# A change to a kernel

A Trainium2 kernel in raw Bass. Each change is traced through the code before it is run; then its result is given, and at the end why.

## The inputs

From the reference program:

~~~python
kernel_name = 'mk_gps_d2_gnn_r16_015d8a'
~~~

The reference program's inputs, by name, type and shape:

~~~text
x: float32 [6250, 256]
src: int32 [100000]
dst: int32 [100000]
edge_weight: float32 [100000]
L0_gnn_W1: float32 [256, 512]
L0_gnn_b1: float32 [512]
L0_gnn_W2: float32 [512, 256]
L0_gnn_b2: float32 [256]
L0_mix_Wq: float32 [256, 256]
L0_mix_Wk: float32 [256, 256]
L0_mix_Wv: float32 [256, 256]
L0_mix_Wm: float32 [256, 256]
L0_mix_W1: float32 [512, 512]
L0_mix_W2: float32 [512, 256]
L0_mix_g1: float32 [256]
L0_mix_b1: float32 [256]
L0_mix_g2: float32 [256]
L0_mix_b2: float32 [256]
L0_ffn_router_w: float32 [32, 256]
L0_ffn_router_b: float32 [32]
L0_ffn_W1: float32 [32, 256, 64]
L0_ffn_b1: float32 [32, 64]
L0_ffn_W2: float32 [32, 64, 256]
L0_ffn_b2: float32 [32, 256]
L1_gnn_weight: float32 [256, 256]
L1_mix_Wq: float32 [4, 256, 256]
L1_mix_Wk: float32 [4, 256, 256]
L1_mix_Wv: float32 [4, 256, 256]
L1_mix_Wo: float32 [4, 256, 256]
L1_mix_bo: float32 [4, 256]
L1_mix_ln1_g: float32 [4, 256]
L1_mix_ln1_b: float32 [4, 256]
L1_mix_W1: float32 [4, 256, 1024]
L1_mix_b1: float32 [4, 1024]
L1_mix_W2: float32 [4, 1024, 256]
L1_mix_b2: float32 [4, 256]
L1_mix_ln2_g: float32 [4, 256]
L1_mix_ln2_b: float32 [4, 256]
L1_ffn_router_w1: float32 [256, 128]
L1_ffn_router_b1: float32 [128]
L1_ffn_router_w2: float32 [128, 6]
L1_ffn_router_b2: float32 [6]
L1_ffn_expert_w1: float32 [6, 256, 256]
L1_ffn_expert_b1: float32 [6, 256]
L1_ffn_expert_w2: float32 [6, 256, 256]
L1_ffn_expert_b2: float32 [6, 256]
L1_ffn_expert_w3: float32 [6, 256, 256]
L1_ffn_expert_b3: float32 [6, 256]
~~~

## The kernel

This version passes the check below. Parts that the changes do not touch are left out, as marked.

~~~python
from contextlib import ExitStack
import concourse.bass as bass
from concourse import mybir
from concourse.alu_op_type import AluOpType as ALU
F32 = mybir.dt.float32
BF16 = mybir.dt.bfloat16
I32 = mybir.dt.int32
U32 = mybir.dt.uint32
ACT = mybir.ActivationFunctionType
AX = mybir.AxisListType
N, D, E = 6250, 256, 100000
T = 125
NT = N // T
CH = 2 * T
NC = N // CH
NP = (NC + 1) // 2
P = 128
# ... lines 18 to 26 left out
NEXP, HEXP = 32, 64
NEXP1 = 6
EPS = 1e-5
ATT_EPS = 1e-6
SCALE = DH ** -0.25
# ... lines 32 to 37 left out
RING = 8
# ... lines 39 to 55 left out
PHASES = ["A0", "B0"] + [x for n in range(LAYERS) for x in (f"A1.{n}", f"B1.{n}")]
# ... lines 57 to 61 left out
def named(now, *names):
    return [(x, now) for x in names]
# ... lines 64 to 68 left out
C0_DVE = (named(1, "h") + named(-1, "x2", "nstats", "nmean", *["n" + x for x in RSQRT], "xn", "pstats", "pmean", "ptake")
          + named(1, "x1", "stats", "mean", *RSQRT, "z", "logit", "max", "arg", "argf", "one", "oneT", "mask"))
# ... lines 71 to 87 stand in the diff
          + named(1, "zT.0", "zT.1") + named(0, "qexp.0", "qexp.1"))
A1_DVE = (named(0, "kmax.0", "kmax.1", "runmax", "negmax", "drop") + named(1, "z.0", "z.1")
          + named(0, "qmax.0", "qmax.1", "keep", "qsub.0", "qsub.1", "qsum.0", "qsum.1", "qrec.0", "qrec.1",
                  "q.0", "q.1", "ctx"))
def slots_of(j):
    return () if not 0 <= j < NP else (0, 1) if 4 * j + 2 < NT else (0,)
def len_of(j):
    return len(slots_of(j))
class Steps:
    def __init__(self, sem, names, total=NC, base=0):
        self.sem, self.count, self.made = sem, {}, base
# ... lines 99 to 104 left out
        self.last = n
    def done(self, name, j):
        return self.sem, self.count[name, j]
    def add(self, name, j):
        self.made += 1
        assert self.count[name, j] == self.made, (name, j)
        return self.sem, 1
# ... lines 112 to 134 left out
        self.sem, self.base, self.names, self.ahead = sem, {}, {}, {}
        self.phase, self.next, self.begun = None, 0, 0
        at = 0
# ... lines 138 to 144 left out
    def done(self, phase, stage, i, s=1):
        names, early = self.names[phase], self.ahead[phase]
        if stage in early:
            if first(i):
                return self.sem, self.base[phase] + 2 * early.index(stage) + s + 1
            i = i - 1
        at = self.base[phase] + 2 * len(early) + 2 * names.index(stage) + s + 1
        return self.sem, i * (2 * len(names)) + at
    def add(self, phase, stage, slots, s=None):
        names, early = self.names[phase], self.ahead[phase]
        n = 2 if s is None else 3 - len(slots)
        if self.phase != phase:
            self.phase, self.next, self.begun = phase, 0, 0
        if self.begun < 2 * len(early):
            assert early[self.begun // 2] == stage, stage
            self.begun += n
            return self.sem, n
        skipped = 0
        if stage not in early and len(slots) == 1:
            while names[self.next // 2] in early:
                self.next += 2
                skipped += 2
        assert names[self.next // 2] == stage and (self.next % 2 if s else not self.next % 2), stage
        self.next += n
        if stage not in early and len(slots) == 1 and set(names[self.next // 2:]) <= set(early):
            skipped += 2 * len(names) - self.next
            self.next = 2 * len(names)
        self.next %= 2 * len(names)
        return self.sem, n + skipped
# ... lines 174 to 178 left out
    def done(self, phase, i, s):
        before = self.phases.index(phase) * (NP - s)
        return self.sems[s], 16 * i + 16 * (before + 1)
# ... lines 182 to 216 left out
def build(nc, a, out):
    ctx = ExitStack()
    with ctx:
        def sb(name, shape, dt=F32):
            return ctx.enter_context(nc.sbuf_tensor("sb_" + name, shape, dt))
        def sem(name):
            return ctx.enter_context(nc.semaphore(name))
# ... lines 224 to 231 stand in the diff
            return x.rearrange("(t p) n -> p t n", p=T)
        state_all = sb("STATE", [128, NT * (D + 1)])
        free_all = sb("FREE", [128, NT * (D + 1)])
        SUM = [x[0:T, :].rearrange("p (t n) -> p t n", n=D + 1) for x in (state_all, free_all)]
        XM = SUM[0][:, :, 0:D]
        MVA = sb("MVA", [T, NT, 2])
        work = {n: sb("work_" + n, [128, 2, 512]) for n in ("XC", "ZT", "QT", "KT", "TM", "FT", "QF")}
        VT = sb("VT", [T, 2, 2, 2, 129])
        HT = sb("HT", [128, 2, 8, CH])
        W0 = sb("W0", [128, 2048])
        W1 = sb("W1", [128, 4096])
        rows = sb("rows", [128, RING, D + 1])
# ... lines 244 to 249 left out
        ident = sb("ident", [128, 128])
        ones = sb("ones", [128, 128])
        lower = sb("lower", [128, 128])
        blocks = sb("blocks", [128, 128])
        iota_t = sb("iota_t", [128, T])
        iota_b = sb("iota_b", [P, NT])
        iota32 = sb("iota32", [T, NEXP])
        iota_p = sb("iota_p", [128, 1])
# ... lines 258 to 262 left out
        STAT, MV = sb("STAT", [T, 2, 2, 6]), sb("MV", [T, 2, 2, 2])
        RV, RY, RT = (sb(n, [T, 2, 2]) for n in ("RV", "RY", "RT"))
        DN = sb("DN", [T, 2, 16])
        KM = sb("KM", [128, 2, 2])
        NM, NEG, AL, RUN = (sb(n, [128, 2]) for n in ("NM", "NEG", "AL", "RUN"))
        LG, OH = sb("LG", [T, 2, 2, NEXP]), sb("OH", [T, 2, 2, NEXP])
        MX, IXF = sb("MX", [T, 2, 2, 8]), sb("IXF", [T, 2, 2, 8])
        IX = sb("IX", [T, 2, 2, 8], U32)
        LM, GD, GA, GB = (sb(n, [T, 2, 2]) for n in ("LM", "GD", "GA", "GB"))
# ... lines 272 to 279 left out
        col_at, at = {}, 0
# ... lines 281 to 290 left out
        def tok(b, s):
            return b[0:T, s, :].rearrange("p (t n) -> p t n", t=2)
        def feat(b, s):
            return b[:, s, 0:2 * CH].rearrange("p (k n) -> p k n", k=2)
        XC, ZT, QT, KT, TM = ([tok(work[n], s) for s in range(2)] for n in ("XC", "ZT", "QT", "KT", "TM"))
        ZB = [tok(work["TM"], s) for s in range(2)]
        FT, QF, PF = ([feat(work[n], s) for s in range(2)] for n in ("FT", "QF", "XC"))
# ... lines 298 to 303 left out
        bank = [ctx.enter_context(nc.psum_tensor(f"bank{n}", [128, 512], F32)) for n in range(8)]
        PA, PB, PC = ([bank[3 * s + n] for s in range(2)] for n in range(3))
        PSUMS = bank[6:8]
        def ptok(b):
            return b[0:T, :].rearrange("p (t n) -> p t n", t=2)
        def pfeat(b):
            return b[:, 0:2 * CH].rearrange("p (k n) -> p k n", k=2)
# ... lines 311 to 332 left out
        vector_rows, router_rows = HT[0:n_cols, 1, 0, 0:128], HT[0:NEXP, 1, 2:4, 0:128]
        w0_router = sb("w0_router", [128, 2, NEXP])
# ... lines 335 to 355 stand in the diff
        LG4, MX4, IX4, STAT4, MV4 = (x[:, :, :, :].rearrange("p s t e -> p (s t) e") for x in (LG, MX, IX, STAT, MV))
        LM4, GD4, GA4, RV4, RY4, RT4 = (four(x) for x in (LM, GD, GA, RV, RY, RT))
        pad_from, pad_at = (carve(2 * NEXP1).rearrange("p (h e) -> p h e", h=2) for _ in range(2))
        pad_rows = carve(2 * NEXP1).bitcast(U32).rearrange("p (h e) -> p h e", h=2)
        tilesT, beganT, endedT = (carve(1, 8) for _ in range(3))
# ... lines 361 to 380 stand in the diff
        pos = [xs(3).bitcast(U32), free_all[:, 8192:8192 + EC].bitcast(U32)]
        rec = [xs(4, 2), free_all[:, 8192 + EC:8192 + 3 * EC]]
# ... lines 383 to 392 left out
        def transfers(name, phases):
            return Transfers([sem(f"{name}_{s}") for s in range(2)], phases)
# ... lines 395 to 406 left out
        c1_pe, c1_act, c1_dve = (Steps(sem(f"c1_{n}"), names, NP)
                                 for n, names in (("pe", C1_PE), ("act", C1_ACT), ("dve", C1_DVE)))
        x_pe, x_act, x_dve = (Steps(sem(f"expert_{n}"), names, NX)
# ... lines 410 to 425 stand in the diff
        for made_so_far, name, names in ((a1_pe, "pe", A1_PE), (a1_act, "act", A1_ACT), (a1_dve, "dve", A1_DVE)):
            a1_sem = sem("a1_" + name)
            for n in range(LAYERS):
                made_so_far.append(Steps(a1_sem, names, NP, made_so_far[-1].last if n else 0))
        norm_step = sem("norm_step")
        xn0_loaded, r_loaded, x2_stored, xn1_stored = ([sem(f"{n}_{s}") for s in range(2)] for n in
# ... lines 432 to 434 left out
        weights_loaded = {p: sem("weights_" + p.replace(".", "_")) for p in PHASES}
        weights_loaded["C0a"], weights_loaded["C0b"] = sem("weights_C0a"), sem("weights_C0b")
        for n in ("gnn1", "exp_up", "exp_rest"):
            weights_loaded[n] = sem("weights_" + n)
        weight_loads = {}
# ... lines 440 to 461 left out
        def wait(engine, mark):
            engine.wait_ge(*mark)
        def hold(engine):
            engine.nop(nofuse=True)
# ... lines 466 to 513 left out
        CHUNKS = ((slice(0, FIRST_COLUMNS), slice(FIRST_COLUMNS, EC)), (slice(0, EC),))
# ... lines 515 to 520 left out
        def _(sp):
            def load(phase, *moves):
                for dst, source in moves:
                    sp.dma_start(dst, source).then_inc(weights_loaded[phase], 16)
                weight_loads[phase] = 16 * len(moves)
# ... lines 526 to 599 left out
            exp_up = a["L0_ffn_W1"].rearrange("e (k p) h -> p k e h", p=128)
# ... lines 601 to 637 left out
            for n in range(LAYERS):
# ... lines 639 to 654 left out
                def load_b1(i, slots, phase=f"B1.{n}"):
# ... lines 656 to 660 left out
                    if phase == f"B1.{LAYERS - 1}":
                        for s in slots:
                            if not first(i):
                                wait(sp, dve_done.done(phase, "xa", i - 1, s))
                            sp.dma_start(XC[s], tiles(x2_d)[:, bass.ds(4 * i + 2 * s, 2), :]).then_inc(x2_read.sems[s], 16)
                pairs_late(sp, load_b1, load_for_next)
            enter_c1(sp)
            def expert(m, e):
                return w1_exp[m][:, e, :, :], byk(a[f"L1_ffn_expert_w{m + 1}"][e])
# ... lines 670 to 679 stand in the diff
                    load_xn1(j + 1, s)
# ... lines 681 to 687 stand in the diff
            wait(sp, c1_dve.end())
            wait(sp, c1_pe.end())
            def by_tile(x):
                return x.rearrange("(t p u) n -> p t (u n)", p=128, u=2)
            def load_tile(t):
                at = sp.value_load(in_of[0:1, t:t + 1], min_val=0, max_val=NEXP1 * CAP_TILES - 1)
                sp.dma_start(XB[t % XRING].rearrange("p u n -> p (u n)").rearrange("p (t n) -> p t n", t=1),
                             by_tile(zs_d)[:, bass.ds(at, 1), :]).then_inc(tile_loaded[t % XRING], 16)
# ... lines 696 to 715 stand in the diff
                ins.then_inc(consts_made, 1)
            def select_where(m, compare, fill, base_, pattern, mult):
# ... lines 718 to 760 left out
            def gather(e, table, t):
                pool.wait_ge(row_free, e * NS + t + 1)
                nc.gpsimd.indirect_dma_start(
                    out=rows[:, t % RING, 0:D], out_offset=None, in_=table,
                    in_offset=bass.IndirectOffsetOnAxis(
# ... lines 766 to 797 left out
            nc.gpsimd.memset(free_all[0:T, :], 0.0).then_inc(sums_zeroed, 1)
# ... lines 799 to 804 left out
            for j in range(NP):
                wait(pool, c1_dve.done("index", j))
                hold(pool)
                for n in range(2 * len_of(j)):
# ... lines 809 to 815 stand in the diff
                for e in range(NEXP1):
# ... lines 817 to 836 stand in the diff
                return nc.scalar.activation(dst, source, func, **k)
            act.wait_ge(consts_turned, 1)
            move(cols[:], PC[0][:, 0:n_cols]).then_inc(consts_turned, 1)
            move(w0_router[:], PC[0][:, 128:128 + 2 * NEXP].rearrange("p (k e) -> p k e", k=2)).then_inc(consts_turned, 1)
            act.wait_ge(consts_turned, 3)
            act.wait_ge(consts_made, 19)
            def body_a0(i, slots):
                for s in slots:
# ... lines 845 to 847 left out
                    move(FT[s], pfeat(PA[s])).then_inc(*act_done.add("A0", "zT", slots, s))
# ... lines 849 to 853 left out
                for name, x in (("k", KT), ("q", QT)):
                    for s in slots:
                        wait(act, dve_done.done("A0", name + "min", i, s))
                        move(x[s], x[s], ACT.Exp).then_inc(*act_done.add("A0", name + "exp", slots, s))
            pairs(act, body_a0)
            def make_context(phase):
# ... lines 860 to 863 left out
                else:
                    n = int(phase[3:])
                    for f in range(2):
                        ins = move(GH[:, f, :], PA[0][:, D * f:D * f + D], ACT.Identity,
                                   bias=col("ln1_b", 2 * n + f), scale=col("ln1_g", 2 * n + f))
# ... lines 869 to 873 left out
            def body_b0(i, slots):
# ... lines 875 to 877 left out
                for s in slots:
                    wait(act, pe_done.done("B0", "mT", i, s))
                    for k in range(2):
                        ins = move(QF[s][:, k, :], pfeat(PA[s])[:, k, :], ACT.Identity,
                                   bias=col("b1", k), scale=col("g1", k))
# ... lines 883 to 890 left out
            def body_c0(j):
                c = j + 1
                def relu_up(p):
                    if 0 <= j < NC:
                        wait(act, c0_pe.done(f"h{p}", j))
                        for b in range(2):
                            ins = move(HT[:, j % 2, (2 * p + b) % 4, :], pfeat(PB[p % 2])[:, b, :], ACT.Relu,
                                       bias=col("exp_b1", 2 * p + b))
# ... lines 899 to 903 left out
                def relu_gnn(h):
                    if 0 <= c < NC:
                        wait(act, c0_pe.done(f"a{h}", c))
                        for b in range(2):
                            ins = move(HT[:, c % 2, 4 + 2 * h + b, :], pfeat(PC[1 - h])[:, b, :], ACT.Relu,
                                       bias=col("gnn_b1", 2 * h + b))
# ... lines 910 to 924 left out
            for n in range(LAYERS):
                def body_a1(j, n=n, phase=f"A1.{n}"):
# ... lines 927 to 942 left out
                    for s in slots_of(j + 1):
                        wait(act, a1_pe[n].done(f"zT.{s}", j + 1))
                        for k in range(2):
                            ins = move(FT[s][:, k, :], pfeat(PSUMS[s])[:, k, :], ACT.Identity,
                                       bias=col("ln1_b", 2 * n + k), scale=col("ln1_g", 2 * n + k))
# ... lines 948 to 956 left out
                def body_b1(i, slots, phase=f"B1.{n}", n=n):
                    for s in slots:
                        wait(act, pe_done.done(phase, "zT", i, s))
                        for k in range(2):
                            ins = move(FT[s][:, k, :], pfeat(PB[s])[:, k, :], ACT.Identity,
                                       bias=col("ln2_b", 2 * n + k), scale=col("ln2_g", 2 * n + k))
                        ins.then_inc(*act_done.add(phase, "zT", slots, s))
                    for p in range(4):
                        for s in slots:
                            wait(act, pe_done.done(phase, f"h{p}", i, s))
                            for b in range(2):
                                ins = move(HT[:, s, 2 * p + b, :], pfeat((PB, PC)[p % 2][s])[:, b, :], ACT.Gelu,
                                           bias=col("up_b", 8 * n + 2 * p + b))
# ... lines 970 to 997 left out
            def relu_tile(t, stage, into, source, m):
                wait(act, x_pe.done(stage, t))
                for b in range(2):
                    ins = move(into[t % 2][:, b, :], whole(source[t % 2])[:, b, :], ACT.Relu,
                               bias=BIAS[:, t % XRING, m, 0, b:b + 1])
                ins.then_inc(*x_act.add(stage, t))
            for b in range(-2, NX + 1):
                if b + 2 < NX:
                    wait(act, x_pe.done("turn", b + 2))
                    move(XT[b % 2], whole(PA[b % 2])).then_inc(*x_act.add("turn", b + 2))
                if 0 <= b + 1 < NX:
                    wait(act, x_dve.done("bias", b + 1))
# ... lines 1010 to 1021 stand in the diff
                wait(dve, dve_done.done(phase, stage, i, s))
# ... lines 1023 to 1070 left out
                def step(ins):
                    ins.then_inc(sort_step, 1)
                    count[0] += 1
                    dve.wait_ge(sort_step, count[0])
# ... lines 1075 to 1359 left out
                def step(ins):
                    ins.then_inc(srec_taken, 1)
                    count[0] += 1
                    dve.wait_ge(srec_taken, count[0])
# ... lines 1364 to 1491 left out
                    nc.vector.tensor_copy(IXF[:, s, :, :], IX[:, s, :, :]).then_inc(*c0_dve.add("argf", c))
# ... lines 1493 to 1672 left out
            def clear(ins):
                ins.then_inc(routing_cleared, 1)
# ... lines 1675 to 1683 stand in the diff
                                              ALU.mult, ALU.add))
            clear(nc.vector.tensor_tensor(pad_from, pad_from, iota_p[:].rearrange("p (u n) -> p u n", u=1)
                                          .to_broadcast([128, 2, NEXP1]), ALU.add))
            def wide(x, n):
                return x.rearrange("p (t u) -> p t u", u=1).to_broadcast([T, x.shape[1], n])
            def body_c1(j):
                def made(stage, ins, n=j):
                    ins.then_inc(*c1_dve.add(stage, n))
# ... lines 1692 to 1697 stand in the diff
                    for t in range(r):
                        ins = nc.vector.scalar_tensor_tensor(XM[:, ch + t, :], ptok(PB[t // 2])[:, t % 2, :],
                                                             DY[:, ch + t:ch + t + 1], XM[:, ch + t, :],
# ... lines 1701 to 1722 left out
                if j >= 0:
                    wait(dve, c1_act.done("pexp", j))
                    made("lsum", nc.vector.tensor_reduce(LM4[:, 0:n], lg, AX.X, ALU.add))
# ... lines 1726 to 1731 left out
                    hold(dve)
# ... lines 1733 to 1756 stand in the diff
                        CAPS.rearrange("p (u e) -> p u e", u=1).to_broadcast([T, n, 8]), ALU.add))
                    made("prod", nc.vector.tensor_tensor(
                        PROD[:, 0:n], ONE[:, 0:n],
                        AT[:, 0:n].rearrange("p t (u e) -> p t u e", u=1).to_broadcast([T, n, 2, 8]), ALU.mult))
                    made("pos", nc.vector.tensor_reduce(POSF[:, at:at + n], PROD[:, 0:n], AX.X, ALU.add))
                    made("index", nc.vector.tensor_copy(POS[:, at:at + n], POSF[:, at:at + n]))
                    made("add", nc.vector.tensor_reduce(ADD, PAIR[:, 0:n].rearrange("p t e -> p e t"), AX.X, ALU.add))
# ... lines 1764 to 1767 left out
            def step(name, ins):
                ins.then_inc(route_step, 1)
                counts[0] += 1
# ... lines 1771 to 1777 stand in the diff
                                                  ALU.mult, ALU.add))
            step("whole", nc.vector.tensor_scalar(tilesT, tilesT, ROUND, ROUND, ALU.add, ALU.subtract))
            nc.vector.tensor_tensor(pad_at, pad_from, COUNTS.rearrange("p (u e) -> p u e", u=1)
                                    .to_broadcast([128, 2, NEXP1]), ALU.add).then_inc(pads_ready, 1)
# ... lines 1782 to 1784 left out
            step("began", nc.vector.tensor_copy(beganT, CUMT))
# ... lines 1786 to 1792 stand in the diff
            step("in0", nc.vector.tensor_tensor(tile_in, tile_in, real, ALU.mult))
# ... lines 1794 to 1812 stand in the diff
            for name in ("exp_up", "exp_rest"):
                dve.wait_ge(weights_loaded[name], weight_loads[name])
            for q in range(ZN):
                dve.wait_ge(z_scattered[q], 64 * sum(len_of(j) for j in range(q, NP, ZN)))
            of_tile = {}
            def take_weights(t, m):
                if t >= 2:
# ... lines 1820 to 1840 stand in the diff
                    take_weights(t, 0)
                    if t >= XRING:
# ... lines 1843 to 1870 stand in the diff
                for k in range(n):
                    for t in range(2):
                        ins = nc.tensor.transpose(dst[:, k, T * t:T * t + T], source[:, t, 128 * k:128 * k + 128],
                                                  ident[0:T, 0:T])
                return ins
# ... lines 1876 to 1917 left out
            def sum_groups_beside(phase, i, k, g0, g1):
                turn, n = turns(phase, i)
# ... lines 1920 to 2098 left out
                def route():
                    if chain:
                        wait(pe, c0_act.done("zT", c))
                        for k in range(2):
                            for t in range(2):
                                ins = nc.tensor.matmul(PC[1][0:T, NEXP * t:NEXP * t + NEXP],
                                                       FT[s][:, k, T * t:T * t + T], w0_router[:, k, :],
                                                       start=(k == 0 and t == 0), stop=(k == 1), skip_group_check=True)
                        ins.then_inc(*c0_pe.add("logit", c))
# ... lines 2108 to 2159 left out
            for n in range(LAYERS):
# ... lines 2161 to 2247 left out
                    sum_groups_beside(phase, i, 3, 2, 4)
                    down(3, "out")
                pairs_next(pe, begin_b1, body_b1)
            enter_c1(pe)
            pe.wait_ge(weights_loaded["gnn1"], weight_loads["gnn1"])
            pe.wait_ge(routing_cleared, 2)
            def body_c1(j):
                if j + 2 < NP:
                    for s in (slots_of(j + 2)):
                        wait(pe, (xn1_read[s], 16 * (j + 3)))
                        sums = SUM[1][:, 4 * (j + 2) + 2 * s:4 * (j + 2) + 2 * s + 2, 0:D]
# ... lines 2259 to 2266 left out
                    if j + 1 >= 0:
                        wait(pe, c1_dve.done("x3", j + 1))
# ... lines 2269 to 2271 left out
                if j >= 0:
                    n = 2 * len_of(j)
                    wait(pe, c1_dve.done("pair", j))
# ... lines 2275 to 2279 left out
                    nc.tensor.matmul(rank, ones[0:T, 0:T], ACC.rearrange("p (u e) -> p u e", u=1).to_broadcast([T, n, 8]),
                                     start=False, stop=True, skip_group_check=True).then_inc(*c1_pe.add("rank", j))
# ... lines 2282 to 2288 stand in the diff
                        for k in range(2):
                            ins = nc.tensor.matmul(PC[s][:, 0:CH], w1_rh[:, k, :], QF[s][:, k, :],
# ... lines 2291 to 2301 left out
            wait(pe, c1_dve.end())
            nc.tensor.matmul(PSUMS[0][:, 0:8], ones[0:T, :], ACC, start=True, stop=True)
            nc.tensor.matmul(PSUMS[0][0:8, 16:17], ACC, ones[0:T, 0:1], start=True, stop=True).then_inc(route_sums, 1)
# ... lines 2305 to 2317 stand in the diff
                return b[:, :].rearrange("p (k n) -> p k n", k=2)
            def expert_of(t):
                return pe.value_load(exp_of[0:1, t:t + 1], min_val=0, max_val=NEXP1 - 1)
# ... lines 2321 to 2326 left out
            for b in range(-2, NX + 1):
                t = b + 2
                if t < NX:
                    s = t % 2
                    pe.wait_ge(tile_loaded[t % XRING], 16 * (t // XRING + 1))
                    if t >= 2:
                        wait(pe, x_act.done("turn", t - 2))
# ... lines 2334 to 2337 left out
                    ins.then_inc(*x_pe.add("turn", t))
                t = b + 1
                if 0 <= t < NX:
# ... lines 2341 to 2343 left out
                    if t >= 2:
                        wait(pe, x_act.done("a", t - 2))
                    layer(PB[s], WX[0][s], XT[s]).then_inc(*x_pe.add("a", t))
                t = b
                if 0 <= t < NX:
                    s = t % 2
                    wait(pe, x_act.done("a", t))
                    wait(pe, x_dve.done("w1", t))
                    if t >= 2:
                        wait(pe, x_act.done("b", t - 2))
                    layer(PC[s], WX[1][s], H1[s]).then_inc(*x_pe.add("b", t))
                t = b - 1
                if t >= 0:
                    s = t % 2
                    e = expert_of(t)
                    wait(pe, x_act.done("b", t))
                    if t >= 2:
                        wait(pe, x_dve.done("y", t - 2))
                    y = whole(PSUMS[s])
                    for u in range(2):
                        for k in range(2):
                            ins = nc.tensor.matmul(y[:, u, :], H2[s][:, k, 128 * u:128 * u + 128],
                                                   w1_exp[2][:, bass.ds(e, 1), k, :]
# ... lines 2367 to 2389 stand in the diff
    from concourse import mybir as _mybir
# ... lines 2391 to 2401 left out
~~~

## The check

Each version is built for the chip and then run in the instruction-level simulator with its race detector on. The run must end, and the outputs must be finite and agree with the reference within bounds. A version can fail by a data race, a semaphore race, a deadlock, NaN or inf, wrong values, a read of memory that it has not written, or a refusal by the build. The simulator fills memory that was never written with NaN and refuses most reads of bytes that still belong to an earlier tile.

## Change 1, to the kernel above

~~~diff
--- before.py
+++ after.py
@@ -71,17 +71,18 @@
 C1_PE = named(2, "hT", "gnn") + named(0, "rank") + named(1, "zT", "rh", "logit")
 C1_ACT = named(2, "hT") + named(0, "pexp", "gexp") + named(1, "zT", "rh")
 C1_DVE = (named(1, "x3", "stats", "mean") + named(0, "logit", "lmax", "lsub") + named(1, *RSQRT)
-          + named(0, "lsum", "lrec", "p", "max", "arg", "argf", "one", "pair", "gdif") + named(1, "z")
+          + named(0, "lsum", "lrec", "p", "max", "arg", "argf", "one", "pair", "gdif") + named(1, "row", "z")
           + named(0, "gsum", "g1", "g2", "at", "prod", "pos", "index", "add", "acc"))
 TILE = 256
-CAP = TILE * ((N + 2 * TILE - 1) // TILE)
+CAP = TILE * ((N + 2 * TILE - 1) // TILE + 1)
 CAP_TILES = CAP // TILE
 NX = (2 * N + NEXP1 * (TILE - 1)) // TILE
 X_PE = named(2, "turn") + named(1, "a") + named(0, "b") + named(-1, "c")
-X_ACT = named(2, "turn") + named(1, "a") + named(0, "b")
-X_DVE = named(2, "w0", "bias") + named(1, "w1") + named(-1, "y")
+X_ACT = named(2, "turn") + named(1, "a") + named(0, "b") + named(-1, "y")
+X_DVE = named(2, "w0", "bias", "shares", "share", "at") + named(1, "w1") + named(-1, "y")
 XRING = 4
-YRING = 3
+ROW, OWNER, SHARE, DW = D, D + 1, D + 3, D + 5
+NOWHERE = float(1 << 16)
 A1_PE = (named(0, "k.0", "k.1") + named(-1, "qT.0", "qT.1") + named(0, "q.0", "q.1", "kT.0", "kT.1")
          + named(1, "zT.0", "zT.1") + named(0, "ctx"))
 A1_ACT = (named(0, "drop", "kexp.0", "kexp.1") + named(-1, "qT.0", "qT.1") + named(0, "kT.0", "kT.1")
@@ -224,8 +225,7 @@
         def dram(name, shape, dt=F32):
             return nc.dram_tensor("scratch_" + name, shape, dt).ap()
         xn0_d, r_d, x2_d, xn1_d, q0_d = (dram(n, [N, D]) for n in ("xn0", "r", "x2", "xn1", "q0"))
-        zs_d = dram("zs", [NEXP1 * CAP, D])
-        ys_d = dram("ys", [NX * TILE, D])
+        zs_d = dram("zs", [NEXP1 * CAP, DW])
         xT_d, qT_d = (dram(n, [NC, 128, 2 * CH]) for n in ("xT", "qT"))
         sorted_d = [dram(f"sorted{e}", [128 * NS, 2]) for e in range(2)]
         def tiles(x):
@@ -335,21 +335,23 @@
         w1_exp = [W1[:, 0:512 * NEXP1].rearrange("p (e k n) -> p e k n", e=NEXP1, k=2)] + [
             free_all[:, 512 * NEXP1 * m:512 * NEXP1 * (m + 1)].rearrange("p (e k n) -> p e k n", e=NEXP1, k=2)
             for m in range(2)]
-        bexp1 = W1[0:NEXP1, 512 * NEXP1:512 * NEXP1 + D]
+        bexp1 = free_all[:, 1024 * NEXP1:1024 * NEXP1 + D * NEXP1].rearrange("p (e n) -> p e n", e=NEXP1)
         w1_rh, w1_router = part(W0, 512, 2, 128), part(W0, 768, 1, NEXP1)
         spare, taken = srec[:, :, :].rearrange("p t c -> p (t c)"), [0]
         def carve(n, of=128):
             taken[0] += n
             assert taken[0] <= 2 * NS
             return spare[0:of, taken[0] - n:taken[0]]
-        POS, Y_AT = (carve(2 * NT, of).bitcast(U32).rearrange("p (t k) -> p t k", k=2) for of in (T, P))
-        GATE, POSF, OWN, SHIFTS = (carve(2 * NT, T).rearrange("p (t k) -> p t k", k=2) for _ in range(4))
-        shift = carve(NEXP1, T)
+        POS = carve(2 * NT, T).bitcast(U32).rearrange("p (t k) -> p t k", k=2)
+        POSF = carve(2 * NT, T).rearrange("p (t k) -> p t k", k=2)
+        ROWID = carve(NT, T)
         ONE, PROD = (carve(64, T).rearrange("p (t k e) -> p t k e", t=4, k=2) for _ in range(2))
         PAIR, AT, P8 = (carve(32, T).rearrange("p (t e) -> p t e", t=4) for _ in range(3))
         ACC, CAPS, ADD = (carve(8, T) for _ in range(3))
-        ZR = [QT, [tok(W0[:, 1024:2048].rearrange("p (s n) -> p s n", s=2), s) for s in range(2)],
-              [tok(HT[:, :, 4:8, :].rearrange("p s b n -> p s (b n)")[:, :, 0:2 * D], s) for s in range(2)]]
+        wide_ht = HT[:, :, :, :].rearrange("p s b n -> p (s b n)")
+        wide_rows = rows[:, :, :].rearrange("p q n -> p (q n)")
+        ZR = [x[0:T, at:at + 4 * DW].rearrange("p (t n) -> p t n", t=4)
+              for x, at in ((wide_ht, CH), (wide_ht, 9 * CH), (wide_rows, 0))]
         ZN = len(ZR)
         def four(x):
             return x[:, :, :].rearrange("p s t -> p (s t)")
@@ -361,20 +363,18 @@
         ended = carve(NX, NEXP1)
         exp_row, real, tile_in = (carve(NX, 1) for _ in range(3))
         exp_of, in_of = (carve(NX, 1).bitcast(I32) for _ in range(2))
+        exp_all = carve(NX)
+        SHARES = carve(4 * XRING).rearrange("p (q u k) -> p q u k", q=XRING, u=2)
+        SHAREOF = carve(2 * XRING).rearrange("p (q u) -> p q u", q=XRING)
+        OUT_AT = carve(2 * XRING).bitcast(U32).rearrange("p (q u) -> p q u", q=XRING)
         BIAS = carve(4 * XRING).rearrange("p (q m u b) -> p q m u b", q=XRING, m=2, u=1)
         WX = [[part(W0, 1024 * m + 512 * s, 2, D) for s in range(2)] for m in range(2)]
-        zero_rows = rows[:, 0, 0:D]
+        zero_rows = wide_rows[:, 4 * DW:5 * DW]
         def halves(name):
             return [work[name][:, s, :].rearrange("p (k n) -> p k n", k=2) for s in range(2)]
-        XB, YB = halves("XC") + halves("ZT"), halves("KT") + halves("TM")
+        XB = [wide_ht[:, 2 * DW * q:2 * DW * (q + 1)].rearrange("p (u n) -> p u n", u=2) for q in range(XRING)]
+        YB = halves("KT") + halves("TM")
         XT, H1, H2 = halves("FT"), halves("QF"), halves("QT")
-        GY = [HT[:, :, :, :].rearrange("p s b n -> p (s b n)")[:, 4 * D * q:4 * D * (q + 1)]
-              .rearrange("p (t k n) -> p t k n", t=2, k=2) for q in range(YRING)]
-        GATE_STEPS = 5
-        GW, GX = (free_all[0:T, 1024 * 9 + 8 * NT * n:1024 * 9 + 8 * NT * (n + 1)].rearrange("p (t e) -> p t e", t=NT)
-                  for n in range(2))
-        GT = [work["FT"][0:8, q, 0:2 * CH] for q in range(2)]
-        BIASED = PB + PC
         def xs(n, w=1):
             return free_all[:, n * EC:(n + w) * EC]
         src_i, dst_i, ew = xs(0).bitcast(I32), xs(1).bitcast(I32), xs(2)
@@ -410,16 +410,13 @@
                               for n, names in (("pe", X_PE), ("act", X_ACT), ("dve", X_DVE)))
         xn1_read = [sem(f"xn1_read_{s}") for s in range(2)]
         z_scattered = [sem(f"z_scattered_{q}") for q in range(ZN)]
-        tile_loaded, y_stored = ([sem(f"{n}_{q}") for q in range(XRING)] for n in ("tile_loaded", "y_stored"))
-        y_gathered = [sem(f"y_gathered_{q}") for q in range(YRING)]
+        tile_loaded = [sem(f"tile_loaded_{q}") for q in range(XRING)]
+        result_added = sem("result_added")
         pads_scattered, pads_ready = sem("pads_scattered"), sem("pads_ready")
         route_step, route_sums = sem("route_step"), sem("route_sums")
-        gate_added, out_stored = sem("gate_added"), sem("out_stored")
-        gates_placed, gates_turned, gates_copied, bias_made = (
-            sem(n) for n in ("gates_placed", "gates_turned", "gates_copied", "bias_made"))
-        routing_cleared, y_placed = sem("routing_cleared"), sem("y_placed")
+        out_stored, routing_cleared = sem("out_stored"), sem("routing_cleared")
         ROUTE_STEPS = ["tiles", "whole", "began", "ended", "done", "row", "real", "in", "rel", "in0",
-                       "last", "exp_of", "in_of"]
+                       "last", "exp_of", "in_of", "exp_all"]
         def route(step):
             return route_step, ROUTE_STEPS.index(step) + 1
         a1_pe, a1_act, a1_dve = [], [], []
@@ -670,10 +667,14 @@
             def load_xn1(j, s):
                 n = 4 * j + 2 * s
                 sp.dma_start(ZT[s], tiles(xn1_d)[:, n:n + 2, :]).then_inc(xn1_read[s], 16)
+            def store_x3(j):
+                wait(sp, c1_dve.done("x3", j))
+                for s in slots_of(j):
+                    n = 4 * j + 2 * s
+                    sp.dma_start(tiles(out)[:, n:n + 2, :], XM[:, n:n + 2, :]).then_inc(out_stored, 16)
             for s in range(2):
                 load_xn1(0, s)
-            load("exp_up", (bexp1, a["L1_ffn_expert_b3"]), *[expert(0, e) for e in range(NEXP1)])
-            sp.wait_ge(routing_cleared, 8)
+            load("exp_up", *[expert(0, e) for e in range(NEXP1)])
             for j in range(NP):
                 wait(sp, c1_pe.done("hT", j))
                 for s in (slots_of(j + 1)):
@@ -681,7 +682,13 @@
                 for n in range(2 * j, min(2 * j + 2, 2 * NEXP1)):
                     dst, source = expert(1 + n // NEXP1, n % NEXP1)
                     sp.dma_start(dst, source).then_inc(weights_loaded["exp_rest"], 16)
-            weight_loads["exp_rest"] = 16 * 2 * NEXP1
+                if j == NP - 4:
+                    sp.dma_start(bexp1, a["L1_ffn_expert_b3"].rearrange("(u e) n -> u e n", u=1)
+                                 .to_broadcast([128, NEXP1, D])).then_inc(weights_loaded["exp_rest"], 16)
+                if j:
+                    store_x3(j - 1)
+            store_x3(NP - 1)
+            weight_loads["exp_rest"] = 16 * (2 * NEXP1 + 1)
             for q in range(ZN):
                 sp.wait_ge(z_scattered[q], 64 * sum(len_of(j) for j in range(q, NP, ZN)))
             sp.wait_ge(pads_scattered, 16 * 2 * NEXP1)
@@ -696,20 +703,12 @@
             wait(sp, route("in_of"))
             for t in range(XRING):
                 load_tile(t)
-            for b in range(-2, NX + 1):
-                t = b + 2
-                if t + XRING < NX:
-                    wait(sp, x_pe.done("turn", t))
-                    load_tile(t + XRING)
-                t = b - 1
-                if t >= 0:
-                    wait(sp, x_dve.done("y", t))
-                    sp.dma_start(by_tile(ys_d)[:, t, :], YB[t % XRING].rearrange("p u n -> p (u n)"))\
-                        .then_inc(y_stored[t % XRING], 16)
-            for j in range(NC):
-                sp.wait_ge(gate_added, 5 * (j + 1))
-                sp.dma_start(tiles(out)[:, 2 * j:2 * j + 2, :], XM[:, 2 * j:2 * j + 2, :]).then_inc(out_stored, 16)
+            for t in range(NX - XRING):
+                wait(sp, x_pe.done("turn", t))
+                wait(sp, x_dve.done("at", t))
+                load_tile(t + XRING)
             sp.wait_ge(out_stored, 16 * NC)
+            sp.wait_ge(result_added, 32 * NX)
         @block.gpsimd
         def _(pool):
             def made(ins):
@@ -809,7 +808,8 @@
                     for k in range(2):
                         nc.gpsimd.indirect_dma_start(
                             out=zs_d, out_offset=bass.IndirectOffsetOnAxis(ap=POS[:, 4 * j + n, k:k + 1], axis=0),
-                            in_=ZR[j % ZN][n // 2][:, n % 2, :], in_offset=None).then_inc(z_scattered[j % ZN], 16)
+                            in_=ZR[j % ZN][:, n, :], in_offset=None).then_inc(z_scattered[j % ZN], 16)
+            pool.wait_ge(routing_cleared, 10)
             pool.wait_ge(pads_ready, 2)
             hold(pool)
             for h in range(2):
@@ -817,20 +817,19 @@
                     nc.gpsimd.indirect_dma_start(
                         out=zs_d, out_offset=bass.IndirectOffsetOnAxis(ap=pad_rows[:, h, e:e + 1], axis=0),
                         in_=zero_rows, in_offset=None).then_inc(pads_scattered, 16)
-            for q in range(XRING):
-                pool.wait_ge(y_stored[q], 16 * ((NX - q + XRING - 1) // XRING))
-            pool.wait_ge(y_placed, 2 * NEXP1 + 2)
-            hold(pool)
-            for j in range(NC):
-                if j >= YRING:
-                    pool.wait_ge(gate_added, 5 * (j - YRING + 1))
-                    hold(pool)
-                for t in range(2):
-                    for k in range(2):
-                        nc.gpsimd.indirect_dma_start(
-                            out=GY[j % YRING][:, t, k, :], out_offset=None, in_=ys_d,
-                            in_offset=bass.IndirectOffsetOnAxis(ap=Y_AT[:, 2 * j + t, k:k + 1], axis=0))\
-                            .then_inc(y_gathered[j % YRING], 16)
+            pool.wait_ge(out_stored, 16 * NC)
+            for t in range(NX):
+                q = t % XRING
+                wait(pool, x_dve.done("at", t))
+                wait(pool, x_act.done("y", t))
+                if t:
+                    pool.wait_ge(result_added, 32 * t)
+                hold(pool)
+                for u in range(2):
+                    nc.gpsimd.indirect_dma_start(
+                        out=out, out_offset=bass.IndirectOffsetOnAxis(ap=OUT_AT[:, q, u:u + 1], axis=0),
+                        in_=YB[q][:, u, :], in_offset=None, bounds_check=N - 1, oob_is_err=False,
+                        compute_op=ALU.add).then_inc(result_added, 16)
         @block.scalar
         def _(act):
             def move(dst, source, func=ACT.Copy, **k):
@@ -1010,12 +1009,12 @@
                     relu_tile(b + 1, "a", H1, PB, 0)
                 if 0 <= b < NX:
                     relu_tile(b, "b", H2, PC, 1)
-            for q in range(NP):
-                n = T * 2 * len_of(q)
-                act.wait_ge(gates_turned, q + 1)
-                if q >= 2:
-                    act.wait_ge(bias_made, 2 * (q - 1))
-                move(GT[q % 2][:, 0:n], PA[q % 2][0:8, 0:n]).then_inc(gates_copied, 1)
+                t = b - 1
+                if t >= 0:
+                    wait(act, x_dve.done("y", t))
+                    for u in range(2):
+                        ins = move(YB[t % XRING][:, u, :], YB[t % XRING][:, u, :], scale=SHAREOF[:, t % XRING, u:u + 1])
+                    ins.then_inc(*x_act.add("y", t))
         @block.vector
         def _(dve):
             def self_wait(phase, stage, i, s=1):
@@ -1675,9 +1674,10 @@
                 cleared[0] += 1
                 dve.wait_ge(routing_cleared, cleared[0])
             clear(nc.vector.memset(zero_rows, 0.0))
+            clear(nc.vector.memset(zero_rows[:, ROW:ROW + 1], NOWHERE))
+            clear(nc.vector.tensor_scalar(ROWID, iota_b[0:T, :], float(T), iota_p[0:T, :], ALU.mult, ALU.add))
             clear(nc.vector.memset(ACC, 0.0))
             clear(nc.vector.memset(P8, -1.0))
-            clear(nc.vector.memset(Y_AT.bitcast(F32), 0.0))
             clear(nc.vector.tensor_scalar(CAPS, iota32[:, 0:8], float(CAP), None, ALU.mult))
             for h in range(2):
                 clear(nc.vector.tensor_scalar(pad_from[:, h, :], iota_b[:, 0:NEXP1], float(CAP), 128.0 * h,
@@ -1692,6 +1692,7 @@
                     wait(dve, c1_dve.done(stage, n))
                 n, r = 2 * len_of(j), 2 * len_of(j + 1)
                 at, ch = 4 * j, 4 * (j + 1)
+                z = ZR[j % ZN]
                 lg = LG4[:, 0:n, 0:NEXP1]
                 if 0 <= j + 1 < NP:
                     wait(dve, c1_pe.done("gnn", j + 1))
@@ -1733,24 +1734,27 @@
                     for t in range(n):
                         ins = nc.vector.max_index(IX4[:, t, :], MX4[:, t, :], P8[:, t, :])
                     made("arg", ins)
-                    made("argf", nc.vector.tensor_copy(OWN[:, at:at + n], IX4[:, 0:n, 0:2]))
+                    made("argf", nc.vector.tensor_copy(z[:, 0:n, OWNER:OWNER + 2], IX4[:, 0:n, 0:2]))
                     made("one", nc.vector.tensor_tensor(
                         ONE[:, 0:n], iota32[:, 0:8].rearrange("p (a b n) -> p a b n", a=1, b=1).to_broadcast([T, n, 2, 8]),
-                        OWN[:, at:at + n].rearrange("p t (k u) -> p t k u", u=1).to_broadcast([T, n, 2, 8]), ALU.is_equal))
+                        z[:, 0:n, OWNER:OWNER + 2].rearrange("p t (k u) -> p t k u", u=1).to_broadcast([T, n, 2, 8]), ALU.is_equal))
                     made("pair", nc.vector.tensor_tensor(PAIR[:, 0:n], ONE[:, 0:n, 0, :], ONE[:, 0:n, 1, :], ALU.add))
                     made("gdif", nc.vector.tensor_tensor(GD4[:, 0:n], MX4[:, 0:n, 1], MX4[:, 0:n, 0], ALU.subtract))
                 if 0 <= j + 1 < NP:
                     if j + 1 >= ZN:
                         wait(dve, (z_scattered[(j + 1) % ZN], 64 * sum(len_of(i) for i in range((j + 1) % ZN, j + 1, ZN))))
+                    nc.vector.tensor_copy(ZR[(j + 1) % ZN][:, 0:r, ROW:ROW + 1],
+                                          ROWID[:, ch:ch + r].rearrange("p (t u) -> p t u", u=1))\
+                        .then_inc(*c1_dve.add("row", j + 1))
                     for t in range(r):
-                        ins = nc.vector.tensor_scalar(ZR[(j + 1) % ZN][t // 2][:, t % 2, :], XM[:, ch + t, :],
+                        ins = nc.vector.tensor_scalar(ZR[(j + 1) % ZN][:, t, 0:D], XM[:, ch + t, :],
                                                       MV4[:, t, 0:1], RY4[:, t:t + 1], ALU.subtract, ALU.mult)
                     ins.then_inc(*c1_dve.add("z", j + 1))
                 if j >= 0:
                     wait(dve, c1_act.done("gexp", j))
                     made("gsum", nc.vector.tensor_scalar(GA4[:, 0:n], GD4[:, 0:n], 1.0, None, ALU.add))
-                    made("g1", nc.vector.reciprocal(GATE[:, at:at + n, 0], GA4[:, 0:n]))
-                    made("g2", nc.vector.tensor_tensor(GATE[:, at:at + n, 1], GD4[:, 0:n], GATE[:, at:at + n, 0], ALU.mult))
+                    made("g1", nc.vector.reciprocal(z[:, 0:n, SHARE], GA4[:, 0:n]))
+                    made("g2", nc.vector.tensor_tensor(z[:, 0:n, SHARE + 1], GD4[:, 0:n], z[:, 0:n, SHARE], ALU.mult))
                     wait(dve, c1_pe.done("rank", j))
                     made("at", nc.vector.tensor_tensor(
                         AT[:, 0:n], PSUMS[1][0:T, 0:8 * n].rearrange("p (t e) -> p t e", t=n),
@@ -1771,7 +1775,7 @@
                 assert ROUTE_STEPS[counts[0] - 1] == name
                 dve.wait_ge(route_step, counts[0])
             COUNTS, COUNTST, CUMT = PSUMS[0][:, 0:NEXP1], PSUMS[0][0:8, 16:17], PSUMS[1][0:8, 0:1]
-            EXPERT, START = PSUMS[1][0:1, 64:64 + NX], PSUMS[1][0:1, 128:128 + NX]
+            EXPERTS, START = PSUMS[1][:, 64:64 + NX], PSUMS[1][0:1, 128:128 + NX]
             turn_no = iota_t[0:1, 0:NX]
             dve.wait_ge(route_sums, 1)
             step("tiles", nc.vector.tensor_scalar(tilesT, COUNTST, 1.0 / TILE, (TILE - 1) / (2.0 * TILE),
@@ -1786,7 +1790,7 @@
             step("ended", nc.vector.tensor_tensor(endedT, beganT, tilesT, ALU.add))
             step("done", nc.vector.tensor_scalar(ended, iota_t[0:NEXP1, 0:NX], endedT[0:NEXP1, :], None, ALU.is_ge))
             dve.wait_ge(route_sums, 3)
-            step("row", nc.vector.tensor_copy(exp_row, EXPERT))
+            step("row", nc.vector.tensor_copy(exp_row, EXPERTS[0:1, :]))
             step("real", nc.vector.tensor_scalar(real, exp_row, NEXP1 - 0.5, None, ALU.is_lt))
             step("in", nc.vector.scalar_tensor_tensor(tile_in, exp_row, float(CAP_TILES), turn_no, ALU.mult, ALU.add))
             step("rel", nc.vector.tensor_tensor(tile_in, tile_in, START, ALU.subtract))
@@ -1794,19 +1798,7 @@
             step("last", nc.vector.tensor_scalar(exp_row, exp_row, float(NEXP1 - 1), None, ALU.min))
             step("exp_of", nc.vector.tensor_copy(exp_of, exp_row))
             step("in_of", nc.vector.tensor_copy(in_of, tile_in))
-            def place_results():
-                placed_so_far = [0]
-                def place(ins):
-                    ins.then_inc(y_placed, 1)
-                    placed_so_far[0] += 1
-                    dve.wait_ge(y_placed, placed_so_far[0])
-                place(nc.vector.scalar_tensor_tensor(shift, PSUMS[1][0:T, 192:192 + NEXP1], float(TILE),
-                                                     CAPS[:, 0:NEXP1], ALU.mult, ALU.subtract))
-                for e in range(NEXP1):
-                    place(nc.vector.tensor_scalar(SHIFTS, OWN, float(e), shift[:, e:e + 1], ALU.is_equal, ALU.mult))
-                    place(nc.vector.tensor_tensor(POSF, POSF, SHIFTS, ALU.add))
-                place(nc.vector.tensor_copy(Y_AT[0:T], POSF))
-            place_results()
+            step("exp_all", nc.vector.tensor_scalar(exp_all, EXPERTS, float(NEXP1 - 1), None, ALU.min))
             biases = cols[:, col_at["exp1_b1"]:col_at["exp1_b1"] + 4 * NEXP1]\
                 .rearrange("p (m e b) -> p m e b", m=2, e=NEXP1)
             wait(dve, c1_pe.end())
@@ -1820,21 +1812,7 @@
                     wait(dve, x_pe.done("ab"[m], t - 2))
                 nc.vector.tensor_copy(WX[m][t % 2].rearrange("p k (u n) -> p u k n", u=1),
                                       w1_exp[m][:, bass.ds(of_tile[t], 1), :, :]).then_inc(*x_dve.add(f"w{m}", t))
-            def place_gates():
-                def wide8(x):
-                    return x.rearrange("p (t u) -> p t u", u=1).to_broadcast([T, NT, 8])
-                def place(n, ins):
-                    ins.then_inc(gates_placed, 1)
-                    dve.wait_ge(gates_placed, n)
-                lanes = iota32[:, 0:8].rearrange("p (u e) -> p u e", u=1).to_broadcast([T, NT, 8])
-                place(1, nc.vector.tensor_tensor(GW, lanes, wide8(OWN[:, :, 0]), ALU.is_equal))
-                place(2, nc.vector.tensor_tensor(GW, GW, wide8(GATE[:, :, 0]), ALU.mult))
-                place(3, nc.vector.tensor_tensor(GX, lanes, wide8(OWN[:, :, 1]), ALU.is_equal))
-                place(4, nc.vector.tensor_tensor(GX, GX, wide8(GATE[:, :, 1]), ALU.mult))
-                place(5, nc.vector.tensor_tensor(GW, GW, GX, ALU.add))
             for b in range(-2, NX + 1):
-                if b == 4:
-                    place_gates()
                 t = b + 2
                 if t < NX:
                     e = of_tile[t] = dve.value_load(exp_of[0:1, t:t + 1], min_val=0, max_val=NEXP1 - 1)
@@ -1843,28 +1821,25 @@
                         wait(dve, x_act.done("b", t - XRING))
                     nc.vector.tensor_copy(BIAS[:, t % XRING], biases[:, :, bass.ds(e, 1), :])\
                         .then_inc(*x_dve.add("bias", t))
+                    q = t % XRING
+                    dve.wait_ge(tile_loaded[q], 16 * (t // XRING + 1))
+                    if t >= XRING:
+                        dve.wait_ge(result_added, 32 * (t - XRING + 1))
+                    nc.vector.scalar_tensor_tensor(SHARES[:, q], XB[q][:, :, OWNER:OWNER + 2], exp_all[:, t:t + 1],
+                                                   XB[q][:, :, SHARE:SHARE + 2], ALU.is_equal, ALU.mult)\
+                        .then_inc(*x_dve.add("shares", t))
+                    wait(dve, x_dve.done("shares", t))
+                    nc.vector.tensor_reduce(SHAREOF[:, q], SHARES[:, q], AX.X, ALU.add)\
+                        .then_inc(*x_dve.add("share", t))
+                    nc.vector.tensor_copy(OUT_AT[:, q], XB[q][:, :, ROW]).then_inc(*x_dve.add("at", t))
                 if 0 <= b + 1 < NX:
                     take_weights(b + 1, 1)
                 t = b - 1
                 if t >= 0:
                     wait(dve, x_pe.done("c", t))
-                    if t >= XRING:
-                        wait(dve, (y_stored[t % XRING], 16 * (t // XRING)))
-                    nc.vector.tensor_copy(YB[t % XRING], PSUMS[t % 2][:, :].rearrange("p (u n) -> p u n", u=2))\
+                    nc.vector.tensor_tensor(YB[t % XRING], PSUMS[t % 2][:, :].rearrange("p (u n) -> p u n", u=2),
+                                            bexp1[:, bass.ds(of_tile[t], 1), :].to_broadcast([128, 2, D]), ALU.add)\
                         .then_inc(*x_dve.add("y", t))
-            for j in range(NC):
-                dve.wait_ge(bias_made, j + 1)
-                nc.vector.tensor_tensor(XM[:, 2 * j:2 * j + 2, :], XM[:, 2 * j:2 * j + 2, :], ptok(BIASED[j % 4]), ALU.add)\
-                    .then_inc(gate_added, 1)
-                dve.wait_ge(y_gathered[j % YRING], 64 * (j // YRING + 1))
-                dve.wait_ge(gate_added, 5 * j + 1)
-                for k in range(2):
-                    for t in range(2):
-                        if k:
-                            dve.wait_ge(gate_added, 5 * j + 2 + t)
-                        x = XM[:, 2 * j + t, :]
-                        nc.vector.scalar_tensor_tensor(x, GY[j % YRING][0:T, t, k, :], GATE[:, 2 * j + t, k:k + 1], x,
-                                                       ALU.mult, ALU.add).then_inc(gate_added, 1)
         @block.tensor
         def _(pe):
             def turn_tok(dst, source, n=2):
@@ -2282,7 +2257,7 @@
                 if 0 <= j + 1 < NP:
                     wait(pe, c1_dve.done("z", j + 1))
                     for s in (slots_of(j + 1)):
-                        ins = turn_tok(pfeat(PA[s]), ZR[(j + 1) % ZN][s])
+                        ins = turn_tok(pfeat(PA[s]), ZR[(j + 1) % ZN][:, 2 * s:2 * s + 2, :])
                     ins.then_inc(*c1_pe.add("zT", j + 1))
                     wait(pe, c1_act.done("zT", j + 1))
                     for s in (slots_of(j + 1)):
@@ -2305,13 +2280,10 @@
             wait(pe, route("whole"))
             nc.tensor.matmul(PSUMS[1][0:8, 0:1], lower[0:8, 0:8], tilesT, start=True, stop=True).then_inc(route_sums, 1)
             wait(pe, route("done"))
-            nc.tensor.matmul(PSUMS[1][0:T, 192:192 + NEXP1], tilesT.to_broadcast([8, T]), lower[0:8, 0:NEXP1],
-                             start=True, stop=True)
-            nc.tensor.matmul(PSUMS[1][0:1, 64:64 + NX], ones[0:NEXP1, 0:1], ended, start=True, stop=True)
+            nc.tensor.matmul(PSUMS[1][:, 64:64 + NX], ones[0:NEXP1, :], ended, start=True, stop=True)
             nc.tensor.matmul(PSUMS[1][0:1, 128:128 + NX], tilesT[0:NEXP1, :], ended, start=True, stop=True)\
                 .then_inc(route_sums, 1)
-            wait(pe, route("in_of"))
-            pe.wait_ge(y_placed, 1)
+            wait(pe, route("exp_all"))
             for name in ("exp_up", "exp_rest"):
                 pe.wait_ge(weights_loaded[name], weight_loads[name])
             def whole(b):
@@ -2367,23 +2339,6 @@
                                                    .rearrange("p u n -> p (u n)"),
                                                    start=(k == 0), stop=(k == 1))
                     ins.then_inc(*x_pe.add("c", t))
-            pe.wait_ge(gates_placed, GATE_STEPS)
-            for q in range(NP):
-                n = 2 * len_of(q)
-                if q >= 2:
-                    pe.wait_ge(gates_copied, q - 1)
-                for t in range(n):
-                    ins = nc.tensor.transpose(PA[q % 2][0:8, T * t:T * t + T], GW[:, 4 * q + t, :], ident[0:T, 0:T])
-                ins.then_inc(gates_turned, 1)
-                pe.wait_ge(gates_copied, q + 1)
-                for j in range(2 * q, 2 * q + len_of(q)):
-                    if j >= 4:
-                        pe.wait_ge(gate_added, 5 * (j - 4) + 1)
-                    for t in range(2):
-                        at = T * (2 * (j - 2 * q) + t)
-                        ins = nc.tensor.matmul(ptok(BIASED[j % 4])[:, t, :], GT[q % 2][0:NEXP1, at:at + T], bexp1,
-                                               start=True, stop=True)
-                    ins.then_inc(bias_made, 1)
 def kernel(**inputs):
     import numpy as _np
     import concourse.bacc as _bacc
~~~

### Trace

1. Hunk by hunk.
- C1_DVE gains "row". CAP grows by one tile. X_ACT gains "y"; X_DVE gains "shares", "share", "at". ROW, OWNER, SHARE, DW are column numbers.
- `zs_d` becomes DW=261 columns wide; `ys_d` goes.
- `bexp1` moves to free_all. ROWID is new, Y_AT/GATE/OWN/SHIFTS go. ZR sits in HT and rows.
- `zero_rows` becomes `wide_rows` columns 1044 to 1305. XB sits in HT. SHARES, SHAREOF, OUT_AT, exp_all are carved.
- Semaphores: y_stored, y_gathered, gate_* and y_placed go; `result_added` comes.
- SP: `store_x3` is added, the wait on `routing_cleared` 8 is removed, the tile loop is simplified.
- Pool: scatters wide rows, waits `routing_cleared` 10, then accumulates into `out`.
- ACT: scales YB by SHAREOF. DVE: clears, metadata, shares, bias add. PE: EXPERTS on all partitions, gate work removed.

2. Sizes. N=6250, T=125, NT=50, NC=25, NP=13; `len_of(12)`=1, so 25 slots in all. CAP = 256*(26+1) = 6912, CAP_TILES=27. NX=(12500+1530)//256=54. `wide_rows` has 8*257=2056 columns, and 5*261=1305 fits. HT holds 2*8*250=4000 columns; ZR[1] ends at 2250+1044=3294, ZR[0] spans 250 to 1294, and XB ends at 8*261=2088. `bexp1` ends at 6144+1536=7680 of 12850. All fit.

3. Are all bytes of a wide row written before the scatter? "row" writes column 256, "z" writes 0 to 255, "argf" writes 257 and 258, "g1"/"g2" write 259 and 260. The pool waits "index" of the same j, which DVE makes after all of these. `zero_rows` is memset whole, then NOWHERE goes into column 256. Pad rows therefore carry share 0 and row 65536, which `bounds_check=N - 1, oob_is_err=False` drops. Closed.

4. Reuse of ZR: `wait(dve, (z_scattered[(j + 1) % ZN], 64 * ...))` stands before the new "row" write, so the preceding scatter of that slot is finished. "argf" and "g1" for j come after that same slot's "z" and before its own scatter. Closed.

5. SP order. `store_x3(j - 1)` waits x3 of j-1, which DVE makes without needing SP's later loads. Increments of `out_stored` total 16*25, equal to `16 * NC`. The pool's accumulate waits for this before it touches `out`. It also waits `result_added` 32*t before turn t, so two read-modify-writes of one row from different turns never overlap, as the Trainium skill's DMA page requires. Within one turn a token occurs once per expert, so the tokens' indices in a tile are unique.

6. The removed SP wait. Does anything still hold the free_all loads? SP waits `c1_pe.done("hT", j)`, and PE enters C1 only after `pe.wait_ge(routing_cleared, 2)`, so DVE has reached the clears. At j the loads end at column 1024(j+1), while sums up to tile 4j+3 end at 1028(j+1). Held.

7. The count of `routing_cleared`. Question: does the pool's new `pool.wait_ge(routing_cleared, 10)` match the increments? `clear` adds 1 per call. Version before: zero_rows 1, ACC 2, P8 3, Y_AT 4, CAPS 5, pad_from for h=0 and h=1 give 6 and 7, the tensor_tensor add gives 8. That agrees with the old `sp.wait_ge(routing_cleared, 8)`.
Version after: zero_rows 1, NOWHERE 2, ROWID 3, ACC 4, P8 5, CAPS 6, pad_from 7 and 8, the add 9. Two calls came and one went, so 8+2-1=9.

8. Could a tenth be hidden? The hunk covers old lines 1675 to 1683, and the printed lines 1684 to 1691 run on without a gap through `def body_c1` and `made`. `clear` is defined at 1673, so earlier DVE lines cannot call it. Later gaps (1701 to 1722, 1726 to 1731, 1764 to 1767, 1782 to 1784) are unseen. They sit in the C1 body and around "acc" and the pads, and are the same before and after. The old total of 8 matched a wait of 8, which speaks against an increment there. On the printed lines the semaphore stops at 9.

9. What follows. The pool finishes the scatters of `zs_d` for all 13 pairs, then stays at `routing_cleared` ≥ 10. The pad scatters never issue. SP passes `z_scattered` and stops at `sp.wait_ge(pads_scattered, 16 * 2 * NEXP1)` = 192. `load_tile` never runs, DVE stops at `dve.wait_ge(tile_loaded[q], 16 * (t // XRING + 1))` for t=0, and PE stops on the same tile. No engine can raise the count. This holds on every schedule.

10. The remaining places. A turn that has no real tile: EXPERTS is 6, `real` is 0, and "in0" sets tile_in to 0, so tile 0 of expert 0 is loaded. `exp_all` is clamped to 5. A row of that tile owned by (0, 5) then gets share for expert 5 and its expert-5 result is added a second time. With 12500 pairs the real tiles lie between 49 and 54, around 52, so such turns are likely. This would be wrong values, but only if the kernel got that far.

11. Ring reuse: YB is rewritten at turn t; the DVE wait `result_added` 32*(t-XRING+1) for t+2-numbered work already covers YB of t-4, since at b the t=b+2 wait is the stronger one. For the last trips the same count was met earlier: at b=NX, t=53 needs turn 49, and the wait made at t=53 gave 32*50. SHAREOF is read by ACT before the accumulate that raises this count. `load_tile(t + XRING)` waits both "turn" and "at" of t, the last reads of XB on PE and on DVE. Closed.

12. Weighing. The double addition of step 10 is probable but never met first. The wait for 10 against 9 increments stops the pool, then SP, DVE and PE, on every schedule. The forecast is that the run hangs before the expert tiles begin.

Verdict before the run: it deadlocks (chance of passing: 4 in 100).

### Result

The version deadlocked.

~~~text
DeadlockException: Deadlock detected!
simulate(): machine quiescent with 26 timeline(s) still parked — deadlock:
  core 0 I-20079: parked on SemWait { wait: SyncWait { sync_type: semaphore, id: 145, ant_name: Some("routing_cleared"), wait_mode: sem_ge_imm, wait_value: Some(10), wait_reg: None }, receive_overhead_ns: 8 }
  core 0 I-23792: parked on SemWait { wait: SyncWait { sync_type: semaphore, id: 127, ant_name: Some("expert_pe"), wait_mode: sem_ge_imm, wait_value: Some(1), wait_reg: None }, receive_overhead_ns: 8 }
  core 0 I-3978: parked on SemWait { wait: SyncWait { sync_type: semaphore, id: 140, ant_name: Some("pads_scattered"), wait_mode: sem_ge_imm, wait_value: Some(192), wait_reg: None }, receive_overhead_ns: 0 }
  core 0 I-49612: parked on SemWait { wait: SyncWait { sync_type: semaphore, id: 135, ant_name: Some("tile_loaded_0"), wait_mode: sem_ge_imm, wait_value: Some(16), wait_reg: None }, receive_overhead_ns: 7 }
  core 0 I-66413: parked on SemWait { wait: SyncWait { sync_type: semaphore, id: 135, ant_name: Some("tile_loaded_0"), wait_mode: sem_ge_imm, wait_value: Some(16), wait_reg: None }, receive_overhead_ns: 29 }
[cut]
~~~

## Trying a fix

Step 7 found it: the printed `clear` calls raise `routing_cleared` to 9, the parked wait asks 10, and `pads_scattered` 192 and `tile_loaded_0` 16 wait behind it; the message is cut. Step 10's clamp, which gives idle turns expert 5's shares, is mended too.

~~~diff
--- before.py
+++ after.py
@@ -810,5 +810,5 @@
                             out=zs_d, out_offset=bass.IndirectOffsetOnAxis(ap=POS[:, 4 * j + n, k:k + 1], axis=0),
                             in_=ZR[j % ZN][:, n, :], in_offset=None).then_inc(z_scattered[j % ZN], 16)
-            pool.wait_ge(routing_cleared, 10)
+            pool.wait_ge(routing_cleared, 9)
             pool.wait_ge(pads_ready, 2)
             hold(pool)
@@ -1799,5 +1799,5 @@
             step("exp_of", nc.vector.tensor_copy(exp_of, exp_row))
             step("in_of", nc.vector.tensor_copy(in_of, tile_in))
-            step("exp_all", nc.vector.tensor_scalar(exp_all, EXPERTS, float(NEXP1 - 1), None, ALU.min))
+            step("exp_all", nc.vector.tensor_copy(exp_all, EXPERTS))
             biases = cols[:, col_at["exp1_b1"]:col_at["exp1_b1"] + 4 * NEXP1]\
                 .rearrange("p (m e b) -> p m e b", m=2, e=NEXP1)
~~~

Nine increments meet a wait for 9, and the ninth follows both writes of `zero_rows`, so the pad scatters start. An idle turn now compares owners 0 to 5 with 6, gets share 0 and adds zeros; `exp_of` stays clamped for the weights. The step count of `exp_all` is unchanged. The risk is in code that has not yet run: two accumulating scatters in flight within one turn, and dropped rows at 65536. Their token rows are distinct, so a pass is likely. Chance of passing: 83 in 100.

The patched version passed the check.

Together with the parked wait for 10, the run confirms that 9 is the full count, and it shows that the pad scatters and the expert turns then finish; it was not run on a chip. The patch cures the deadlock and gives up nothing. The second edit was not run alone, so neither its need nor its effect is proven. PE's `pe.wait_ge(routing_cleared, 2)` keeps an outdated number: the second clear was `ACC`, which is now the fourth. A later wait covers `ACC`, so this is no fault in the patched version.

## Why change 1 failed

The rule is the arithmetic of `wait_ge`: a wait for at least a count ends only if the increments that can reach the semaphore add up to at least that count. It comes from the code, where each `clear` adds 1. Before the change the eight clears met a wait for exactly 8, on SP; the new wait on Pool has one more than its clears. A chip would hang too, since no instruction could raise the count; not run.

The trace in hindsight. The forecast was right. Step 7 decided it by counting, and step 9 followed the stall through SP to the first tile, as the message prints; both hold.

Step 8 rested on left-out lines; the parked wait, and the pass with a wait for 9, settle that no tenth increment occurred. Step 10 is not settled: the patched version takes the clamp off `exp_all` together with the new count, so no printed run shows whether the clamp alone would have failed the check. Step 6 closed the removed SP wait; the patched version passes without that wait, but `enter_c1` is not printed. The trace did not notice that PE's wait for 2 no longer reached `ACC`. The rank matmul still finds it cleared, since PE first waits for `c1_dve.done("pair", j)`, which DVE makes after all its clears.

To carry over. When a change adds or removes calls that each raise a shared semaphore, recount every increment and compare the total, and each intermediate count, with every literal in the waits on it.
